# A change to a kernel

A Trainium2 kernel in raw Bass. Each change is traced through the code before it is run; then its result is given, and at the end why.

## The inputs

From the reference program:

~~~python
kernel_name = 'mk_decoder_preln_d1_seqx_r4_d9ed11'
~~~

The reference program's inputs, by name, type and shape:

~~~text
x: float32 [64, 128, 256]
ctx_1024: float32 [64, 128, 256]
L0_attn_qkv_w: float32 [256, 768]
L0_attn_qkv_b: float32 [768]
L0_attn_rq_w: float32 [256, 64]
L0_attn_rq_b: float32 [64]
L0_attn_rkv_w: float32 [256, 128]
L0_attn_rkv_b: float32 [128]
L0_attn_rout_w: float32 [64, 256]
L0_attn_rout_b: float32 [256]
L0_attn_out_w: float32 [256, 256]
L0_attn_out_b: float32 [256]
L0_attn_gl_w: float32 [16, 1]
L0_attn_gr_w: float32 [16, 1]
L0_xattn_Wq: float32 [256, 256]
L0_xattn_bq: float32 [256]
L0_xattn_Wk: float32 [256, 256]
L0_xattn_bk: float32 [256]
L0_xattn_Wv: float32 [256, 256]
L0_xattn_bv: float32 [256]
L0_xattn_gamma: float32 [256]
L0_xattn_beta: float32 [256]
L0_ffn_slot_init: float32 [64, 256]
L0_ffn_slot_scale: float32 [64, 1]
L0_ffn_w1: float32 [128, 512]
L0_ffn_b1: float32 [128]
L0_ffn_w2: float32 [64, 128]
L0_ffn_b2: float32 [64]
L0_ffn_gru_wih: float32 [768, 256]
L0_ffn_gru_whh: float32 [768, 256]
L0_ffn_gru_bih: float32 [768]
L0_ffn_gru_bhh: float32 [768]
L0_ffn_wv: float32 [256, 256]
L0_ffn_bv: float32 [256]
L0_ffn_wo: float32 [256, 256]
L0_ffn_bo: float32 [256]
L0_ffn_tau: float32 [1]
~~~

## The kernel

This version passes the check below. Parts that the changes do not touch are left out, as marked.

~~~python
from contextlib import ExitStack
import concourse.bass as bass
from concourse import mybir
F32 = mybir.dt.float32
BF16 = mybir.dt.bfloat16
ALU = mybir.AluOpType
ACT = mybir.ActivationFunctionType
AX = mybir.AxisListType
B, S, D = 64, 128, 256
C = D // 128
H, HD = 16, 16
LH, LAT = 4, S // 2
HW = 32
ONE = HD + 1
VW = H * (HD + 1)
NPAIR = B // 2
PT = 2 * S
# ... lines 18 to 38 left out
    def count(self, per, k):
        return self.i * (self.by * per) + (self.off * per + k)
    def turn(self, per, k):
        return self.i * (self.by // 2 * per) + (self.off // 2 * per + k)
def wait(eng, sem, value):
    if isinstance(value, int) and value <= 0:
        return
    eng.wait_ge(sem, value)
# ... lines 47 to 54 left out
def decoder(nc, a, out):
    with ExitStack() as ctx:
# ... lines 57 to 61 left out
        bank = [score_banks[:, b, :] for b in range(4)]
        side_banks = ctx.enter_context(nc.psum_tensor("side_banks", [128, 4, 512], F32))
# ... lines 64 to 112 left out
class CrossWeights:
    def __init__(self, nc, scope, sem):
# ... lines 115 to 119 left out
        self.w_v = sb("w_v_b", [128, C, D])
        self.b_v = sb("b_v_b", [128, D])
# ... lines 122 to 133 left out
def local_attention(nc, scope, sem, a, score_banks, side_banks, x_sb, ident, ident_bf, cross):
# ... lines 135 to 139 left out
    RV = LH * HD
# ... lines 141 to 144 left out
    w_v = sb("w_v", [128, C, VW + RV])
    b_v = sb("b_v", [128, VW + RV])
# ... lines 147 to 204 left out
    k_bank, q_bank, av_bank, back_bank = (side_banks[:, b, :] for b in range(4))
    v_bank, xT_bank, maxT_bank = (k_bank, q_bank), k_bank, av_bank
    lat_bank, latT_bank, lo_bank = av_bank, back_bank, (av_bank, back_bank)
    two_banks = side_banks[:, 0:2, :]
    mixT_bank, out_bank = back_bank, back_bank
# ... lines 210 to 220 left out
    q_filled, q_ready, k_filled, k_ready = s("q_filled"), s("q_ready"), s("k_filled"), s("k_ready")
    v_filled, v_ready = s("v_filled"), s("v_ready")
# ... lines 223 to 242 left out
    with nc.Block() as block:
        @block.sync
        def _(sp):
# ... lines 246 to 271 left out
            sp.dma_start(w_rout[HD:HD + 1, 0:D], a["attn_rout_b"].unsqueeze(0)).then_inc(out_loaded, 16)
# ... lines 273 to 280 left out
            sp.dma_start(cross.w_v[:], a["xattn_v_w"]).then_inc(cross_loaded, 16)
            for tile, src in ((cross.b_v, a["xattn_v_b"]), (cross.gamma, a["xattn_gamma"]), (cross.beta, a["xattn_beta"])):
# ... lines 283 to 289 left out
        def _(pe):
            def transpose_x(at):
                pe.wait_ge(xn_ready, at.count(1, 1))
                wait(pe, v_ready, at.count(2, -1))
                for tt in range(2):
                    for c in range(C):
                        mm = pe.transpose(xT_bank[:, c * PT + tt * S:c * PT + tt * S + S],
# ... lines 297 to 303 left out
            def project_k(at, e):
# ... lines 305 to 310 left out
                project(k_bank, e, 2).then_inc(k_filled, 1)
            def project_q(at, e):
                project(q_bank, e, 0).then_inc(q_filled, 1)
            def project_lat(at):
# ... lines 315 to 318 left out
                for c in range(C):
                    for tt in range(2):
                        half = slice(HALF * tt, HALF * tt + HALF)
                        pe.matmul(lat_bank[half, 256:384], w_lat[:, c, 0:HALF], xn_t[:, c, S * tt:S * tt + S],
# ... lines 323 to 328 left out
                for c in range(C):
                    mm = pe.matmul(lat_bank[:, 448:512], pooled[:, c, :], w_v[:, c, VW:],
                                   start=(c == 0), stop=(c == C - 1), skip_group_check=True)
                mm.then_inc(lat_filled, 1)
            def project_v(at, tt):
# ... lines 334 to 338 left out
                else:
                    pe.wait_ge(q_ready, at.count(1, 1))
                for c in range(C):
                    mm = pe.matmul(v_bank[tt][:, 0:VW], xn_t[:, c, S * tt:S * tt + S], w_v[:, c, 0:VW],
                                   start=(c == 0), stop=(c == C - 1), skip_group_check=True)
                mm.then_inc(v_filled, 1)
            def lat_scores(at):
# ... lines 346 to 348 left out
                pe.wait_ge(v_ready, at.count(2, 2))
# ... lines 350 to 362 left out
            def lat_values(at):
                pe.wait_ge(lT_ready, at.count(1, 1))
                pe.wait_ge(lat_ready, at.count(3, 3))
                pe.wait_ge(maxT_ready, at.count(2, 2))
                pe.sem_inc(pe_turn, 1)
                for tt in range(2):
                    half = slice(LAT * tt, LAT * tt + LAT)
                    for h in range(LH):
                        mm = pe.matmul(lo_bank[tt][HW * h:HW * h + HW, 0:128], rv_heads[at.par][half, h, :],
                                       lat_t[half, h, :], start=True, stop=True, skip_group_check=True)
                mm.then_inc(lo_filled, 1)
# ... lines 374 to 390 left out
            def scores(at, tt):
                if tt == 0:
                    pe.wait_ge(q_ready, at.count(1, 1))
# ... lines 394 to 404 left out
                for keys in range(2):
                    for e in range(2):
                        for i in range(4):
                            blocks = near_far(half(e), i)[:, :, 64:192].rearrange("p s (l k) -> p s l k", l=2)
                            pe.matmul(blocks[:, :, :, 32 * keys:32 * keys + 32], mask_to[group(i), keys, :],
                                      mask[group(i), keys, :, :].unsqueeze(1).to_broadcast([32, 2, 2, 32]),
                                      start=(keys == 0), stop=False, skip_group_check=True)
                for late in range(2):
                    for e in range(2):
                        for i in range(4):
                            mm = pe.matmul(near_far(half(e), i)[:, :, 128 * (1 - late):128 * (1 - late) + 64 * (1 + late)],
                                           q_f[at.par][group(i), e, S * tt + 64 * late:S * tt + 64 * late + 64],
                                           k_z[at.par][group(i), e, :, S * tt:S * tt + 64 * (1 + late)],
                                           start=False, stop=True, skip_group_check=True)
                mm.then_inc(sc_filled, 1)
            def max_transpose(at, tt):
# ... lines 421 to 427 left out
                pe.transpose(maxT_bank[:].bitcast(BF16)[:, 0:128], max_part[:, tt, :], ident_bf[:]).then_inc(maxT_filled, 1)
            def scores_t(at, tt):
# ... lines 430 to 433 left out
                toks = slice(S * tt, S * tt + S)
# ... lines 435 to 446 left out
            def values(at, tt):
                if tt == 0:
                    pe.wait_ge(v_ready, at.count(2, 2))
# ... lines 450 to 452 left out
                for h in range(H):
# ... lines 454 to 457 left out
                    mm = pe.matmul(av_bank[HW * j:HW * j + HW, 128 * g:128 * g + 128], v_heads[at.par][:, tt, h, :],
                                   probs_t[tt][:, 4 * g + slot_j, :], start=True, stop=True, skip_group_check=True)
                mm.then_inc(av_filled, 1)
            def back(at, tt):
# ... lines 462 to 466 left out
                for g in range(4):
                    mm = pe.transpose(back_bank[:, 128 * g:128 * g + 128], av_t[tt][:, g, :], ident[:])
# ... lines 469 to 484 left out
            def step(at):
                prev, old, following = at.back(), at.back(2), at.back(-1)
                if prev.real:
                    scores(prev, 0)
                if old.real:
                    back(old, 0)
                    remote_out(old)
                    values(old, 1)
                if prev.real:
                    scores(prev, 1)
                    max_transpose(prev, 0)
                if at.real:
                    project_k(at, 0)
                    project_k(at, 1)
                if old.real:
                    back(old, 1)
                if at.real:
                    project_q(at, 0)
                if prev.real:
                    scores_t(prev, 0)
                if at.real:
                    project_lat(at)
                    project_q(at, 1)
                if prev.real:
                    lat_transpose(prev)
                    max_transpose(prev, 1)
# ... lines 511 to 519 stand in the diff
                    transpose_x(following)
                if prev.real:
                    values(prev, 0)
                if old.real:
                    mix_transpose(old)
                if at.real:
                    lat_scores(at)
                if old.real:
                    project_out(old)
            pe.wait_ge(ident_made, 2)
            transpose_x(At(0, 0))
            pairs(pe, step, TAIL, ahead=1)
        @block.scalar
        def _(act):
            def copy_xn(at):
                act.wait_ge(xnT_filled, at.count(1, 1))
                wait(act, v_filled, at.count(2, 0))
                nc.scalar.activation(xn_t[:].rearrange("p c t -> p (c t)"), xT_bank[:],
                                     ACT.Copy).then_inc(xnT_ready, 1)
            def evac_k(at):
                act.wait_ge(k_filled, at.count(2, 2))
                wait(act, sct_filled, at.count(2, -2))
                if at.off == 0:
                    act.wait_ge(bias_made, 1)
                for half in range(2):
                    for e in range(2):
                        ins = nc.scalar.activation(k_z[at.par][:, e, half, :], k_bank[:, e * PT:e * PT + PT], ACT.Identity,
# ... lines 547 to 549 left out
            def evac_q(at):
                act.wait_ge(q_filled, at.count(2, 2))
                wait(act, sct_filled, at.count(2, -2))
                for e in range(2):
                    ins = nc.scalar.activation(q_f[at.par][:, e, :], q_bank[:, e * PT:e * PT + PT], ACT.Identity,
                                               bias=b_qk[:, e:e + 1])
                ins.then_inc(q_ready, 1)
# ... lines 557 to 561 left out
            def copy_lat_t(at):
                act.wait_ge(lT_filled, at.count(1, 1))
                wait(act, lo_filled, at.count(1, 0))
                nc.scalar.activation(lat_t[:].rearrange("p h t -> p (h t)"), latT_bank[:], ACT.Copy).then_inc(lT_ready, 1)
# ... lines 566 to 575 left out
            def copy_max(at, tt):
                act.wait_ge(maxT_filled, at.count(2, tt + 1))
                wait(act, sct_filled, at.count(2, tt - 1))
                nc.scalar.activation(max_t[:, tt, :], maxT_bank[:].bitcast(BF16)[:, 0:128],
# ... lines 580 to 586 left out
            def evac_av(at, tt):
                act.wait_ge(av_filled, at.count(2, tt + 1))
                wait(act, back_filled, at.count(2, tt - 1))
                nc.scalar.activation(av_t[tt][:].rearrange("p g t -> p (g t)"), av_bank[:],
# ... lines 591 to 596 left out
                act.wait_ge(mixT_filled, at.count(1, 1))
                wait(act, out_filled, at.count(1, 0))
                nc.scalar.activation(mix_t[:].rearrange("p t c n -> p (t c n)"), mixT_bank[:],
                                     ACT.Copy).then_inc(mixT_ready, 1)
            def by_group(w):
                return w[:].rearrange("p c g (hh d) -> p (c g) hh d", d=HD)
            def by_dim(w):
                return w[:].rearrange("p c g (d hh) -> p (c g) hh d", d=HD)
            def step(at):
                prev, old, following = at.back(), at.back(2), at.back(-1)
                if prev.real:
                    exp_lat(prev)
                if old.real:
                    copy_remote(old)
                    evac_av(old, 1)
                if prev.real:
                    copy_max(prev, 0)
                if at.real:
                    evac_k(at)
                if prev.real:
                    exp(prev, 0)
                if old.real:
# ... lines 619 to 628 stand in the diff
                if following.real:
                    copy_xn(following)
                if prev.real:
                    evac_av(prev, 0)
                if old.real:
                    copy_mix(old)
            copy_xn(At(0, 0))
            act.wait_ge(lat_loaded, 16)
            nc.scalar.activation(w_lat[:, :, HALF:], w_lat[:, :, HALF:], ACT.Copy, scale=0.5).then_inc(weights_made, 1)
            act.wait_ge(v_loaded, 16)
            nc.scalar.activation(w_v[:, :, VW:], raw_v[:, :, D:], ACT.Copy, scale=0.5).then_inc(weights_made, 1)
            nc.scalar.activation(w_v[:, :, 0:VW].rearrange("p c (h n) -> p c h n", n=HD + 1)[:, :, :, 0:HD],
                                 raw_v[:, :, 0:D].rearrange("p c (h n) -> p c h n", n=HD), ACT.Copy).then_inc(weights_made, 1)
            pairs(act, step, TAIL, ahead=1)
            act.wait_ge(cross_loaded, CROSS_LOADED)
            nc.scalar.activation(by_group(cross.w_qk), by_dim(raw_cross), ACT.Copy).then_inc(cross_made, 1)
            act.wait_ge(cross_made, 2)
        @block.vector
        def _(dve):
            def x_rows(at, tt):
                return x_sb[:, bass.ds(at.row + tt, 1), :].rearrange("p s d -> p (s d)")
            def x_pair(at):
# ... lines 651 to 672 left out
            def evac_lat(at):
# ... lines 674 to 676 left out
                nc.vector.scalar_tensor_tensor(rk_z[:], lat_bank[:, 384:448].unsqueeze(1).to_broadcast([128, LH, LAT]),
                                               b_lat[:, 1:2], head_rows[:].unsqueeze(2).to_broadcast([128, LH, LAT]),
                                               ALU.add, ALU.mult).then_inc(lat_ready, 1)
                wait(dve, lo_filled, at.count(1, -1))
                nc.vector.tensor_tensor(rv_heads[at.par][:, :, 0:HD], heads(lat_bank[:, 448:512], HD),
                                        heads(b_v[:, VW:], HD), ALU.add).then_inc(lat_ready, 1)
            def bias_v(at, tt):
                dve.wait_ge(v_filled, at.count(2, tt + 1))
                wait(dve, av_filled, at.count(2, -2))
                nc.vector.tensor_tensor(v_heads[at.par][:, tt, :, 0:HD + 1], heads(v_bank[tt][:, 0:VW], HD + 1),
                                        heads(b_v[:, 0:VW], HD + 1), ALU.add).then_inc(v_ready, 1)
            def lat_center(at):
                dve.wait_ge(ls_filled, at.count(1, 1))
                nc.vector.tensor_tensor(lat_masked[:].rearrange("p h t l -> p t h l"),
                                        two_banks[:, :, 0:LH * LAT].rearrange("p t (h l) -> p t h l", l=LAT),
                                        mask_lat[:].unsqueeze(1).to_broadcast([128, 2, LH, LAT]), ALU.add).then_inc(ls_step, 1)
# ... lines 693 to 697 left out
                nc.vector.tensor_tensor(lat_s[:].rearrange("p h t l -> p (h t) l"),
                                        lat_masked[:].rearrange("p h t l -> p (h t) l"),
                                        lat_max[:].rearrange("p h t -> p (h t)").unsqueeze(2)
                                        .to_broadcast([128, 2 * LH, LAT]), ALU.subtract).then_inc(ls_step, 1)
            def lat_norm(at):
# ... lines 703 to 709 left out
                nc.vector.scalar_tensor_tensor(lat_w[:].rearrange("p h t l -> p (h t) l"),
                                               lat_p[:].rearrange("p h t l -> p (h t) l"), lat_rows[:, 0:1],
                                               lat_inv[:].rearrange("p h t -> p (h t)").unsqueeze(2)
                                               .to_broadcast([128, 2 * LH, LAT]),
# ... lines 714 to 729 left out
            def normalise(at, tt):
                dve.wait_ge(back_filled, at.count(2, tt + 1))
                src = heads(back_bank[:], HW)
# ... lines 733 to 738 left out
                nc.vector.tensor_tensor(heads(attn[:, tt, :], HD), src[:, :, 0:HD],
                                        inv[:, tt, :].unsqueeze(2).to_broadcast([128, H, HD]),
# ... lines 741 to 755 left out
            def gate_columns():
                dve.wait_ge(v_loaded, 16)
                nc.vector.tensor_copy(heads(b_v[:, 0:VW], HD + 1)[:, :, 0:HD], heads(raw_bv[:, 0:D], HD)).then_inc(gates_step, 1)
                nc.vector.tensor_copy(b_v[:, VW:], raw_bv[:, D:]).then_inc(gates_step, 1)
                products = gate_terms[:].rearrange("p c (h n) -> p c h n", n=HD)
                by_l = gate_l[:].unsqueeze(1).unsqueeze(1)
                nc.vector.tensor_tensor(products[:, 0:2], raw_v[:, :, 0:D].rearrange("p c (h n) -> p c h n", n=HD),
                                        by_l.to_broadcast([128, 2, H, HD]), ALU.mult)
                nc.vector.tensor_tensor(products[:, 2:3], raw_bv[:, 0:D].rearrange("p (h n) -> p h n", n=HD).unsqueeze(1),
                                        by_l.to_broadcast([128, 1, H, HD]), ALU.mult).then_inc(made_terms, 1)
                dve.wait_ge(made_terms, 1)
                nc.vector.tensor_reduce(w_v[:, :, 0:VW].rearrange("p c (h n) -> p c h n", n=HD + 1)[:, :, :, HD],
                                        products[:, 0:2], AX.X, ALU.add).then_inc(gates_step, 1)
                nc.vector.tensor_reduce(heads(b_v[:, 0:VW], HD + 1)[:, :, HD], products[:, 2], AX.X,
                                        ALU.add).then_inc(gates_step, 1)
                dve.wait_ge(gates_step, 4)
            def remote_columns():
                dve.wait_ge(out_loaded, OUT_LOADED)
                nc.vector.tensor_tensor(heads(gate_terms[:, 3, :], HD), heads(w_rout[:, 0:D], HD),
                                        gate_r[:].unsqueeze(1).to_broadcast([128, H, HD]), ALU.mult).then_inc(gates_step, 1)
                dve.wait_ge(gates_step, 5)
                nc.vector.tensor_reduce(w_rout[:, D:], heads(gate_terms[:, 3, :], HD), AX.X, ALU.add).then_inc(gates_step, 1)
            def step(at):
                prev, old = at.back(), at.back(2)
                following, second = at.back(-1), at.back(-2)
# ... lines 781 to 794 left out
                if following.real:
                    x_scale(following)
                if old.real:
                    gate_value(old)
                if at.real:
                    bias_v(at, 0)
# ... lines 801 to 803 left out
                if at.real:
                    bias_v(at, 1)
                if second.real:
                    x_moments()
                if following.real:
                    pool_tokens(following)
# ... lines 810 to 838 left out
            nc.vector.tensor_tensor(b_k[:], b_qk[:, 2:4].unsqueeze(1).to_broadcast([128, 2, 2]),
                                    cross.row_half[:].unsqueeze(2).to_broadcast([128, 2, 2]), ALU.mult).then_inc(bias_made, 1)
# ... lines 841 to 846 left out
            nc.vector.tensor_copy(cross.slot_rows[:], cross.row_slot[:].unsqueeze(2).to_broadcast([128, 4, 128])).then_inc(zeroed, 1)
# ... lines 848 to 851 left out
            nc.vector.tensor_copy(mask_to[:, 1, 0:32], cross.diagonal[:, 0:1].to_broadcast([128, 32])).then_inc(zeroed, 1)
            nc.vector.tensor_copy(mask_to[:, 1, 32:64], cross.diagonal[:]).then_inc(zeroed, 1)
            nc.vector.tensor_copy(cross.mask_to[:, 1, 0:32], cross.diagonal[:, 31:32].to_broadcast([128, 32])).then_inc(zeroed, 1)
# ... lines 855 to 866 left out
            nc.vector.tensor_tensor(cross.b_k[:], cross.b_qk[:, 2:4].unsqueeze(1).to_broadcast([128, 2, 2]),
                                    cross.row_half[:].unsqueeze(2).to_broadcast([128, 2, 2]), ALU.mult).then_inc(cross_made, 1)
            dve.wait_ge(cross_made, 2)
        @block.gpsimd
        def _(pool):
# ... lines 872 to 885 left out
            def bias_x(at):
# ... lines 887 to 889 left out
                nc.gpsimd.tensor_tensor(x_bias[:], x_pair(at), b_out[:].unsqueeze(1).to_broadcast([128, 2, D]),
# ... lines 891 to 896 left out
            def mix(at):
                pool.wait_ge(mix_step, at.count(2, 1))
                pool.wait_ge(gate_ready, at.count(1, 1))
                nc.gpsimd.tensor_tensor(gated[:].rearrange("p t (h n) -> p (t h) n", n=HD),
                                        less[:].rearrange("p t (h n) -> p (t h) n", n=HD),
                                        gate[:].rearrange("p t h -> p (t h)").unsqueeze(2)
                                        .to_broadcast([128, 2 * H, HD]), ALU.mult).then_inc(mix_step, 1)
# ... lines 904 to 959 left out
def cross_attention(nc, scope, sem, a, score_banks, bank, x_sb, ident, ident_bf, cross, slot_weights):
# ... lines 961 to 969 left out
    out_stats = sb("out_stats", [128, 2, 6])
    out_moments = sb("out_moments", [128, 2, 2])
    out_var_eps = sb("out_var_eps", [128, 2])
    out_rstd = sb("out_rstd", [128, 2])
    xn = sb("xn", [128, 2, D])
    xn_t = sb("xn_t", [128, C, PT])
    ctx_t = sb("ctx_t", [128, C, PT])
    q_f = [sb(f"q_f{i}", [128, 2, PT]) for i in range(2)]
    k_z = [sb(f"k_z{i}", [128, 2, 2, PT]) for i in range(2)]
    v_raw = sb("v_raw", [128, 2, D])
    v_heads = [sb(f"v_heads{i}", [128, 2, H, HW]) for i in range(2)]
    q_tok = [sb(f"q_tok{i}", [128, 2, D]) for i in range(2)]
    neg_max = sb("neg_max", [128, 2, H])
    max_part = sb("max_part", [128, 2, 128], BF16)
    max_t = sb("max_t", [128, 2, 128], BF16)
    probs_t = [sb(f"probs_t{i}", [128, H, 128]) for i in range(2)]
    av_t = [sb(f"av_t{i}", [128, 4, 128]) for i in range(2)]
    sums = sb("sums", [128, 2, H])
    inv = sb("inv", [128, 2, H])
    attn = sb("attn", [128, 2, D])
    summed = sb("summed", [128, 2, D])
    normed = sb("normed", [128, 2, D])
    scaled = sb("scaled", [128, 2, D])
    shifted = sb("shifted", [128, 2, D])
    k_bank, q_bank, av_bank, back_bank = bank[4:8]
    v_bank, ctxT_bank, xT_bank, maxT_bank, qT_bank = k_bank, k_bank, q_bank, av_bank, back_bank
    all_scores = score_banks[:, :, 0:384].rearrange("p b (s k) -> p b s k", s=2)
    set_up = s("set_up")
    ctx_loaded = [s(f"ctx_loaded{i}") for i in range(2)]
    ln_step, ln_eps, ln_scaled, xn_ready = s("ln_step"), s("ln_eps"), s("ln_scaled"), s("xn_ready")
    xnT_filled, xnT_ready, ctxT_filled, ctxT_ready = s("xnT_filled"), s("xnT_ready"), s("ctxT_filled"), s("ctxT_ready")
    q_filled, q_ready, k_filled, k_ready = s("q_filled"), s("q_ready"), s("k_filled"), s("k_ready")
    v_filled, v_ready, v_relu = s("v_filled"), s("v_ready"), s("v_relu")
    qT_filled, qT_ready = s("qT_filled"), s("qT_ready")
    sc_filled, max_done, max_step = s("sc_filled"), s("max_done"), s("max_step")
    maxT_filled, maxT_ready = s("maxT_filled"), s("maxT_ready")
    sct_filled, exp_done, masked = s("sct_filled"), s("exp_done"), s("masked")
    av_filled, av_ready, back_filled = s("av_filled"), s("av_ready"), s("back_filled")
    sum_step, attn_ready, sum_ready = s("sum_step"), s("attn_ready"), s("sum_ready")
    norm_step, norm_eps, norm_scaled, norm_ready = s("norm_step"), s("norm_eps"), s("norm_scaled"), s("norm_ready")
    shift_step, x_done = s("shift_step"), s("x_done")
    pool_turn, pe_turn = cross.pool_turn, cross.pe_turn
    source = a["ctx"].rearrange("s p d -> p s d")
    TAIL = 3
    def more(at):
        return not isinstance(at.i, int) or at.off + 1 < NPAIR
    with nc.Block() as block:
        @block.sync
        def _(sp):
            def load(at):
                wait(sp, ctxT_filled, at.count(1, -1))
                wait(sp, ctx_loaded[at.par], at.turn(16, 0))
                sp.dma_start(ctx_in[at.par][:], source[:, bass.ds(at.row, 2), :]).then_inc(ctx_loaded[at.par], 16)
            def step(at):
                if at.back(-2).real:
                    load(at.back(-2))
            load(At(0, 0))
            load(At(0, 1))
            slot_weights.load(sp)
            pairs(sp, step, TAIL, ahead=1)
            sp.wait_ge(slot_weights.loaded, slot_weights.all_loaded)
        @block.tensor
        def _(pe):
            def transpose_x(at):
                pe.wait_ge(xn_ready, at.count(1, 1))
                wait(pe, q_ready, at.count(1, 0))
                for tt in range(2):
                    for c in range(C):
                        mm = pe.transpose(xT_bank[:, c * PT + tt * S:c * PT + tt * S + S],
                                          xn[:, tt, 128 * c:128 * c + 128], ident[:])
# ... lines 1040 to 1046 stand in the diff
                                          ctx_in[at.par][:, tt, 128 * c:128 * c + 128], ident[:])
                mm.then_inc(ctxT_filled, 1)
            def project(dst, e, first, src):
                for c in range(C):
                    mm = pe.matmul(dst[:, e * PT:e * PT + PT], cross.w_qk[:, c, first + e, :], src[:, c, :],
                                   start=(c == 0), stop=(c == C - 1), skip_group_check=True)
                return mm
            def project_k(at, e):
                if e == 0:
                    pe.wait_ge(ctxT_ready, at.count(1, 1))
                project(k_bank, e, 2, ctx_t).then_inc(k_filled, 1)
            def project_q(at, e):
                if e == 0:
                    pe.wait_ge(xnT_ready, at.count(1, 1))
                project(q_bank, e, 0, xn_t).then_inc(q_filled, 1)
            def project_v(at, tt):
                if tt == 0:
                    pe.wait_ge(k_ready, at.count(1, 1))
                for c in range(C):
                    mm = pe.matmul(v_bank[:, D * tt:D * tt + D], ctx_t[:, c, S * tt:S * tt + S], cross.w_v[:, c, :],
                                   start=(c == 0), stop=(c == C - 1), skip_group_check=True)
                mm.then_inc(v_filled, 1)
            def transpose_q(at):
                pe.wait_ge(q_ready, at.count(1, 1))
                wait(pe, attn_ready, at.count(2, -2))
                for tt in range(2):
                    for e in range(2):
                        mm = pe.transpose(qT_bank[:, D * tt + 128 * e:D * tt + 128 * e + 128],
                                          q_f[at.par][:, e, S * tt:S * tt + S], ident[:])
                mm.then_inc(qT_filled, 1)
            def group(i):
                return slice(32 * i, 32 * i + 32)
            def half(i):
                return slice(64 * i, 64 * i + 64)
            def near_far(rows, i):
                return score_banks[rows, i, 0:384].rearrange("p (s k) -> p s k", s=2)
            def slot(i, j):
                return score_banks[:, i, 128 * j:128 * j + 128]
            def scores(at, tt):
                if tt == 0:
                    pe.wait_ge(q_ready, at.count(1, 1))
                    pe.wait_ge(k_ready, at.count(1, 1))
                else:
                    pe.wait_ge(max_done, at.count(2, 1))
                    pe.sem_inc(pe_turn, 1)
                if tt == 0:
                    wait(pe, exp_done, at.count(2, 0))
                    pe.sem_inc(pe_turn, 1)
                for keys in range(2):
                    for e in range(2):
                        for i in range(4):
                            blocks = near_far(half(e), i)[:, :, 64:192].rearrange("p s (l k) -> p s l k", l=2)
                            pe.matmul(blocks[:, :, :, 32 * keys:32 * keys + 32], cross.mask_to[group(i), keys, :],
                                      cross.mask[group(i), keys, :, :].unsqueeze(1).to_broadcast([32, 2, 2, 32]),
                                      start=(keys == 0), stop=False, skip_group_check=True)
                for late in range(2):
                    for e in range(2):
                        for i in range(4):
                            mm = pe.matmul(near_far(half(e), i)[:, :, 128 * (1 - late):128 * (1 - late) + 64 * (1 + late)],
                                           q_f[at.par][group(i), e, S * tt + 64 * late:S * tt + 64 * late + 64],
                                           k_z[at.par][group(i), e, :, S * tt:S * tt + 64 * (1 + late)],
                                           start=False, stop=True, skip_group_check=True)
                mm.then_inc(sc_filled, 1)
            def max_transpose(at, tt):
# ... lines 1111 to 1115 left out
                pe.transpose(maxT_bank[:].bitcast(BF16)[:, 0:128], max_part[:, tt, :], ident_bf[:]).then_inc(maxT_filled, 1)
            def scores_t(at, tt):
# ... lines 1118 to 1121 left out
                toks = slice(S * tt, S * tt + S)
# ... lines 1123 to 1134 left out
            def values(at, tt):
                if tt == 0:
                    pe.wait_ge(v_relu, at.count(1, 1))
# ... lines 1138 to 1140 left out
                for h in range(H):
# ... lines 1142 to 1145 left out
                    mm = pe.matmul(av_bank[HW * j:HW * j + HW, 128 * g:128 * g + 128], v_heads[at.par][:, tt, h, :],
                                   probs_t[tt][:, 4 * g + slot_j, :], start=True, stop=True, skip_group_check=True)
                mm.then_inc(av_filled, 1)
            def back(at, tt):
# ... lines 1150 to 1154 left out
                for g in range(4):
                    mm = pe.transpose(back_bank[:, 128 * g:128 * g + 128], av_t[tt][:, g, :], ident[:])
                mm.then_inc(back_filled, 1)
            def step(at):
                prev, old, following = at.back(), at.back(2), at.back(-1)
# ... lines 1160 to 1162 left out
                    back(old, 0)
                if at.real:
                    project_k(at, 0)
                if old.real:
                    values(old, 1)
                if prev.real:
                    scores(prev, 1)
                    max_transpose(prev, 0)
                if old.real:
                    back(old, 1)
                if at.real:
                    project_k(at, 1)
                    project_q(at, 0)
                if prev.real:
                    scores_t(prev, 0)
                if at.real:
                    project_q(at, 1)
                    project_v(at, 0)
                if prev.real:
                    max_transpose(prev, 1)
                    scores_t(prev, 1)
                if at.real:
                    project_v(at, 1)
                    transpose_q(at)
                if following.real:
                    transpose_x(following)
                    transpose_ctx(following)
                if prev.real:
                    values(prev, 0)
            pe.wait_ge(set_up, 4)
            transpose_ctx(At(0, 0))
            transpose_x(At(0, 0))
            pairs(pe, step, TAIL, ahead=1)
        @block.scalar
        def _(act):
            def copy_xn(at):
                act.wait_ge(xnT_filled, at.count(1, 1))
                wait(act, q_filled, at.count(2, 0))
                nc.scalar.activation(xn_t[:].rearrange("p c t -> p (c t)"), xT_bank[:],
                                     ACT.Copy).then_inc(xnT_ready, 1)
            def copy_ctx(at):
                act.wait_ge(ctxT_filled, at.count(1, 1))
                wait(act, v_filled, at.count(2, 0))
                nc.scalar.activation(ctx_t[:].rearrange("p c t -> p (c t)"), ctxT_bank[:],
                                     ACT.Copy).then_inc(ctxT_ready, 1)
            def evac_k(at):
                act.wait_ge(k_filled, at.count(2, 2))
                wait(act, sct_filled, at.count(2, -2))
                for half in range(2):
                    for e in range(2):
                        ins = nc.scalar.activation(k_z[at.par][:, e, half, :], k_bank[:, e * PT:e * PT + PT], ACT.Relu,
                                                   bias=cross.b_k[:, half, e:e + 1],
                                                   scale=cross.row_half[:, half:half + 1])
                ins.then_inc(k_ready, 1)
            def evac_q(at):
                act.wait_ge(q_filled, at.count(2, 2))
                wait(act, sct_filled, at.count(2, -2))
                for e in range(2):
                    ins = nc.scalar.activation(q_f[at.par][:, e, :], q_bank[:, e * PT:e * PT + PT], ACT.Relu,
# ... lines 1222 to 1228 stand in the diff
            def copy_q_tok(at):
                act.wait_ge(qT_filled, at.count(1, 1))
                wait(act, sum_ready, at.count(1, -1))
                for tt in range(2):
                    ins = nc.scalar.activation(
                        q_tok[at.par][:, tt, :].rearrange("p (r e n) -> p e r n", e=2, n=HD),
                        qT_bank[:, D * tt:D * tt + D].rearrange("p (e r n) -> p e r n", e=2, n=HD), ACT.Copy)
                ins.then_inc(qT_ready, 1)
            def copy_max(at, tt):
                act.wait_ge(maxT_filled, at.count(2, tt + 1))
                wait(act, sct_filled, at.count(2, tt - 1))
                nc.scalar.activation(max_t[:, tt, :], maxT_bank[:].bitcast(BF16)[:, 0:128],
                                     ACT.Copy).then_inc(maxT_ready, 1)
            def exp(at, tt):
                act.wait_ge(sct_filled, at.count(2, tt + 1))
                wait(act, av_filled, at.count(2, tt - 1))
                nc.scalar.activation(probs_t[tt][:].rearrange("p h q -> p (h q)"),
                                     score_banks[:].rearrange("p b n -> p (b n)"), ACT.Exp,
                                     scale=SCALE).then_inc(exp_done, 1)
            def evac_av(at, tt):
                act.wait_ge(av_filled, at.count(2, tt + 1))
                wait(act, back_filled, at.count(2, tt - 1))
                nc.scalar.activation(av_t[tt][:].rearrange("p g t -> p (g t)"), av_bank[:],
                                     ACT.Copy).then_inc(av_ready, 1)
            def step(at):
                prev, old, following = at.back(), at.back(2), at.back(-1)
                if old.real:
                    evac_av(old, 1)
                if prev.real:
                    copy_max(prev, 0)
                if at.real:
                    evac_k(at)
                if prev.real:
                    exp(prev, 0)
                    copy_max(prev, 1)
                if at.real:
                    evac_q(at)
                if prev.real:
                    exp(prev, 1)
                if at.real:
                    copy_q_tok(at)
                    relu_v(at)
                if following.real:
                    copy_xn(following)
                    copy_ctx(following)
                if prev.real:
                    evac_av(prev, 0)
            copy_ctx(At(0, 0))
            copy_xn(At(0, 0))
            pairs(act, step, TAIL, ahead=1)
        @block.vector
        def _(dve):
            def x_rows(at, tt):
                return x_sb[:, bass.ds(at.row + tt, 1), :].rearrange("p s d -> p (s d)")
            def norm_stats(src, stats, step):
                for tt in range(2):
                    ins = nc.vector.bn_stats(stats[:, tt, :], src(tt))
                ins.then_inc(step, 1)
            def norm_moments(moments, stats, step):
                for tt in range(2):
                    ins = nc.vector.bn_aggr(moments[:, tt, :], stats[:, tt, :])
                ins.then_inc(step, 1)
            def norm_scale(src, dst, moments, rstd, done):
                for tt in range(2):
                    ins = nc.vector.tensor_scalar(dst[:, tt, :], src(tt), moments[:, tt, 0:1], rstd[:, tt:tt + 1],
                                                  ALU.subtract, ALU.mult)
                ins.then_inc(done, 1)
            def x_stats(at):
                norm_stats(lambda tt: x_rows(at, tt), stats, ln_step)
            def x_moments():
                norm_moments(moments, stats, ln_step)
            def x_scale(at):
                dve.wait_ge(ln_scaled, at.count(1, 1))
                wait(dve, xnT_filled, at.count(1, 0))
                norm_scale(lambda tt: x_rows(at, tt), xn, moments, rstd, xn_ready)
            def row_max(at, tt):
                dve.wait_ge(sc_filled, at.count(2, tt + 1))
                for late in range(2):
                    ins = nc.vector.tensor_reduce(neg_max[:, tt, :].rearrange("p (i s l) -> p i s l", i=4, s=2)[:, :, :, late],
                                                  all_scores[:, :, :, 128 * (1 - late):128 * (1 - late) + 64 * (1 + late)],
                                                  AX.X, ALU.max, negate=True)
                ins.then_inc(max_done, 1)
            def max_parts(at, tt):
                dve.wait_ge(max_done, at.count(2, tt + 1))
                wait(dve, maxT_filled, at.count(2, tt - 1))
                parts = max_part[:, tt, :].rearrange("p (i u j) -> p u i j", i=4, j=4)
                src = neg_max[:, tt, :].rearrange("p (i j) -> p i j", j=4)
# ... lines 1316 to 1326 stand in the diff
                nc.vector.tensor_scalar(sums[:, tt, :], src[:, :, ONE], 1e-30, None, ALU.max).then_inc(sum_step, 1)
                dve.wait_ge(sum_step, at.count(4, 2 * tt + 1))
                nc.vector.reciprocal(inv[:, tt, :], sums[:, tt, :]).then_inc(sum_step, 1)
                dve.wait_ge(sum_step, at.count(4, 2 * tt + 2))
                wait(dve, sum_ready, at.count(1, 0))
                nc.vector.tensor_tensor(attn[:, tt, :].rearrange("p (h n) -> p h n", n=HD), src[:, :, 0:HD],
                                        inv[:, tt, :].unsqueeze(2).to_broadcast([128, H, HD]),
                                        ALU.mult).then_inc(attn_ready, 1)
            def sum_stats(at):
                dve.wait_ge(sum_ready, at.count(1, 1))
                norm_stats(lambda tt: summed[:, tt, :], out_stats, norm_step)
            def sum_moments():
                norm_moments(out_moments, out_stats, norm_step)
            def out_scale(at):
                dve.wait_ge(norm_scaled, at.count(1, 1))
                wait(dve, x_done, at.count(1, 0))
                norm_scale(lambda tt: summed[:, tt, :], normed, out_moments, out_rstd, norm_ready)
            def step(at):
                prev, old, older = at.back(), at.back(2), at.back(3)
                following, second = at.back(-1), at.back(-2)
                if prev.real:
                    row_max(prev, 0)
                    max_parts(prev, 0)
                if old.real:
                    normalise(old, 0)
                if older.real:
                    out_scale(older)
                if prev.real:
                    row_max(prev, 1)
                    max_parts(prev, 1)
                if old.real:
                    normalise(old, 1)
                if following.real:
                    x_scale(following)
                if old.real:
                    sum_stats(old)
                if second.real:
                    x_stats(second)
                    dve.wait_ge(ln_step, second.count(2, 1))
# ... lines 1366 to 1372 stand in the diff
                    x_moments()
            for i in range(2):
                nc.vector.memset(v_heads[i][:], 0.0).then_inc(set_up, 1)
            nc.vector.memset(max_part[:], 0.0).then_inc(set_up, 1)
            dve.wait_ge(set_up, 3)
            for i in range(2):
                ins = nc.vector.memset(v_heads[i][:, :, :, ONE:ONE + 1], 1.0)
            ins.then_inc(set_up, 1)
            for k in range(2):
                x_stats(At(0, k))
                dve.wait_ge(ln_step, 2 * k + 1)
                x_moments()
                if k == 0:
                    x_scale(At(0, 0))
            pairs(dve, step, TAIL, ahead=1)
        @block.gpsimd
        def _(pool):
            def x_pair(at):
                return x_sb[:, bass.ds(at.row, 2), :]
            def one_over_deviation(at, moments, var_eps, rstd, step, with_eps, done):
                pool.wait_ge(step, at.count(2, 2))
                nc.gpsimd.tensor_tensor(var_eps[:], moments[:, :, 1], cross.eps[:], ALU.add).then_inc(with_eps, 1)
                pool.wait_ge(with_eps, at.count(1, 1))
# ... lines 1396 to 1412 left out
            def scale_normed(at):
                pool.wait_ge(norm_ready, at.count(1, 1))
                nc.gpsimd.tensor_tensor(scaled[:], normed[:], cross.gamma[:].unsqueeze(1).to_broadcast([128, 2, D]),
                                        ALU.mult).then_inc(shift_step, 1)
                pool.wait_ge(shift_step, at.count(2, 1))
                nc.gpsimd.tensor_tensor(shifted[:], scaled[:], cross.beta[:].unsqueeze(1).to_broadcast([128, 2, D]),
# ... lines 1419 to 1438 left out
def slots(nc, scope, sem, a, out, bank, x_sb, ident, w):
# ... lines 1440 to 1498 left out
    with nc.Block() as block:
        @block.vector
        def _(dve):
# ... lines 1502 to 1508 left out
            nc.vector.tensor_copy(bv_cols[:], w.bv[:].unsqueeze(2).to_broadcast([128, C, 128])).then_inc(prep_v, 1)
# ... lines 1510 to 1577 left out
    with nc.Block() as block:
# ... lines 1579 to 1589 left out
        def _(pe):
# ... lines 1591 to 1598 left out
            def route(at):
                pe.wait_ge(hid_ready, at.count(1, 1))
                wait(pe, logit_ready, at.count(1, 0))
                for tt in range(2):
                    mm = pe.matmul(logit_bank[:, SLOTS * tt:SLOTS * tt + SLOTS], h_t[:, S * tt:S * tt + S], w.w2[:],
                                   start=True, stop=True, skip_group_check=True)
                mm.then_inc(logit_filled, 1)
            def transpose_x(at):
                pe.wait_ge(xn_ready, at.count(1, 1))
                wait(pe, xnT_ready, at.count(1, 0))
                for tt in range(2):
                    for c in range(C):
                        mm = pe.transpose(tr_bank[:, c * PT + tt * S:c * PT + tt * S + S],
# ... lines 1612 to 1709 left out
        def _(dve):
# ... lines 1711 to 1739 left out
            def route_logits(at):
                dve.wait_ge(logit_filled, at.count(1, 1))
                wait(dve, exp_ready, at.count(1, 0))
                nc.vector.scalar_tensor_tensor(logits[:], logit_bank[:, 0:2 * SLOTS].rearrange("p (t n) -> p t n", t=2),
                                               inv_tau[:, 0:1], w.b2[:].unsqueeze(1).to_broadcast([128, 2, SLOTS]),
# ... lines 1745 to 1793 left out
            def step(at):
                following, second = at.back(-1), at.back(-2)
                norms = at.real and following.real
                routed, fed, updated, given = (at.back(k) for k in (1, 2, 3, 4))
                if norms:
                    dve.wait_ge(ln_step, following.count(2, 1))
# ... lines 1800 to 1810 left out
                if at.real and second.real:
                    dve.wait_ge(ln_step, following.count(2, 2))
# ... lines 1813 to 1818 left out
                if norms:
                    norm_scale(following)
# ... lines 1821 to 1836 left out
        def _(pool):
# ... lines 1838 to 1852 left out
            def bias_x(at):
                wait(pool, y_ready, at.count(1, 0))
                nc.gpsimd.tensor_tensor(x_bias[:], x_sb[:, bass.ds(at.row, 2), :],
                                        w.b_o[:].unsqueeze(1).to_broadcast([128, 2, D]), ALU.add).then_inc(xb_ready, 1)
# ... lines 1857 to 1867 left out
def kernel(**inputs):
# ... lines 1869 to 1920 left out
    out = nc.dram_tensor("out", (B, S, D), mb.dt.float32, kind="ExternalOutput").ap()
    decoder(nc, args, out)
    return run_bass_kernel_spmd(nc, [arrays], core_ids=[0]).results[0]["out"]
~~~

## The check

Each version is built for the chip and then run in the instruction-level simulator with its race detector on. The run must end, and the outputs must be finite and agree with the reference within bounds. A version can fail by a data race, a semaphore race, a deadlock, NaN or inf, wrong values, a read of memory that it has not written, or a refusal by the build. The simulator fills memory that was never written with NaN and refuses most reads of bytes that still belong to an earlier tile. The race detector takes semaphore waits and drains, with what follows from them, as order. Queue order serves between TensorE's matmuls and transposes, except in the row-tile case below; on another engine it does not order a compute instruction's write after an earlier compute instruction's read, whatever the distance. It also counts as data races, when nothing orders them, two engines on one PSUM bank and 32-partition quadrant, reads included; two matmuls from different row tiles of one tiling mode into one bank and quadrant; and two Pool instructions in which different Q7 cores both read or both write the same 16 partitions, the cores being counted from each operand's start partition. A wait on an engine's compute instruction covers its earlier compute instructions. Most reads of SBUF or PSUM bytes last written under another tensor's name are refused, padding included.

## Change 1, to the kernel above

~~~diff
--- before.py
+++ after.py
@@ -511,9 +511,8 @@
                 if at.real:
                     project_v(at, 0)
                 if prev.real:
+                    lat_values(prev)
                     scores_t(prev, 1)
-                if prev.real:
-                    lat_values(prev)
                 if at.real:
                     project_v(at, 1)
                 if following.real:
@@ -619,10 +618,9 @@
                     gate_tanh(old)
                 if prev.real:
                     copy_max(prev, 1)
+                    copy_lat_t(prev)
                 if at.real:
                     evac_q(at)
-                if prev.real:
-                    copy_lat_t(prev)
                 if prev.real:
                     copy_lat_out(prev)
                     exp(prev, 1)
@@ -1040,7 +1038,7 @@
                 mm.then_inc(xnT_filled, 1)
             def transpose_ctx(at):
                 pe.wait_ge(ctx_loaded[at.par], at.turn(16, 16))
-                wait(pe, v_ready, at.count(1, 0))
+                wait(pe, v_ready, at.count(2, 0))
                 for tt in range(2):
                     for c in range(C):
                         mm = pe.transpose(ctxT_bank[:, c * PT + tt * S:c * PT + tt * S + S],
@@ -1222,7 +1220,7 @@
                                                bias=cross.b_qk[:, e:e + 1])
                 ins.then_inc(q_ready, 1)
             def relu_v(at):
-                act.wait_ge(v_ready, at.count(1, 1))
+                act.wait_ge(v_ready, at.count(2, 2))
                 wait(act, av_filled, at.count(2, -2))
                 nc.scalar.activation(v_heads[at.par][:, :, :, 0:HD], v_raw[:].rearrange("p t (h n) -> p t h n", n=HD),
                                      ACT.Relu).then_inc(v_relu, 1)
@@ -1316,11 +1314,11 @@
                 nc.vector.tensor_copy(parts[:, 0], src).then_inc(max_step, 1)
                 dve.wait_ge(max_step, at.count(4, 2 * tt + 1))
                 nc.vector.tensor_tensor(parts[:, 1], src, parts[:, 0], ALU.subtract).then_inc(max_step, 1)
-            def bias_v(at):
-                dve.wait_ge(v_filled, at.count(2, 2))
-                wait(dve, v_relu, at.count(1, 0))
-                nc.vector.tensor_tensor(v_raw[:], v_bank[:].rearrange("p (t d) -> p t d", t=2),
-                                        cross.b_v[:].unsqueeze(1).to_broadcast([128, 2, D]), ALU.add).then_inc(v_ready, 1)
+            def bias_v(at, tt):
+                dve.wait_ge(v_filled, at.count(2, tt + 1))
+                if tt == 0:
+                    wait(dve, v_relu, at.count(1, 0))
+                nc.vector.tensor_tensor(v_raw[:, tt, :], v_bank[:, D * tt:D * tt + D], cross.b_v[:], ALU.add).then_inc(v_ready, 1)
             def normalise(at, tt):
                 dve.wait_ge(back_filled, at.count(2, tt + 1))
                 src = back_bank[:].rearrange("p (h n) -> p h n", n=HW)
@@ -1366,7 +1364,8 @@
                 if old.real:
                     dve.wait_ge(norm_step, old.count(2, 1))
                 if at.real:
-                    bias_v(at)
+                    bias_v(at, 0)
+                    bias_v(at, 1)
                 if old.real:
                     sum_moments()
                 if second.real:
~~~

### Trace

1. The hunks, in order.
 - PE step, local: `lat_values(prev)` moves ahead of `scores_t(prev, 1)`. It touches av_bank and back_bank (as `lo_bank`), `lat_t`, `rv_heads`, `lo_filled` and `pe_turn`.
 - ACT step, local: `copy_lat_t(prev)` moves ahead of `evac_q(at)`. It touches back_bank (as `latT_bank`), `lat_t` and `lT_ready`.
 - `transpose_ctx`, cross: the wait on `v_ready` goes from count(1, 0) to count(2, 0). Bank: `ctxT_bank` = k_bank.
 - `relu_v`, cross: the wait goes from count(1, 1) to count(2, 2). Reads `v_raw`.
 - `bias_v`, cross: split by `tt`; half of `v_bank`, half of `v_raw`, one `v_ready` increment per half.
 - DVE step, cross: two calls in place of one.

2. Local, ACT order: can `copy_lat_t(prev)` block something that `lat_transpose(prev)` needs? ACT now runs `copy_max(prev, 1)`, `copy_lat_t(prev)`, `evac_q(at)`. PE issues `lat_transpose(prev)` and then `max_transpose(prev, 1)`. `copy_max(prev, 1)` already waits for `maxT_filled` from the later of those two, and TensorE matmuls complete in order, so `lT_filled` has arrived by then. The other wait, `wait(act, lo_filled, at.count(1, 0))`, needs for prev = p the value p, which is `lat_values(p-1)` of the step before. For p = 0 it is skipped; for p = 5 it needs 5. No new blocker arises.

3. Local, PE order: does `lat_values(prev)` wait on anything that now follows it? It waits on `lT_ready` p+1, `lat_ready` 3p+3 and `maxT_ready` 2p+2. The first and third come from ACT ahead of `evac_q(at)` and `exp(prev, 1)`. `copy_max(prev, 1)` waits `sct_filled` 2p, already reached by the preceding pair's second `scores_t`. `lat_ready` 3p+3 is `evac_lat(p)`, called for the pair when it was `at`. None needs `scores_t(prev, 1)`, so there is no cycle in these lines.

4. Local, banks: who else is on av_bank or back_bank when `lat_values` starts writing? back_bank held latT, whose reader has signalled `lT_ready`. av_bank held maxT, whose reader has signalled `maxT_ready`. `project_lat(at)` also wrote av_bank columns 256:512 earlier in the step, read by DVE `evac_lat(at)`. `max_transpose(prev, 1)` writes the same bank before `lat_values` in both orders, and its waits are in lines 421 to 427, left out. The move does not bring `lat_values` ahead of that write. `scores_t` writes the score banks, not these.

5. Local, coverage lost by the swap: `lT_ready` used to imply `evac_q(at)` done. The later `project_v(at, 1)` states `pe.wait_ge(q_ready, at.count(1, 1))` itself. `lo_filled` used to imply `scores_t(prev, 1)`. The cross version of `exp` shows its own `sct_filled` wait; the local body is left out. `max_t`, `k_z` and `q_f` rewrites each carry their own `sct_filled` wait. Nothing printed loses its order.

6. Cross, counts of `v_ready`: two increments per pair. After pair 0 it is 2, after pair 1 it is 4, after the last pair (31) it is 64. `transpose_ctx(p+1)` waits 2(p+1), both halves of pair p; `transpose_ctx(At(0, 0))` gets 0 and skips. `relu_v(p)` waits 2p+2, so the whole of `v_raw` is written. Both thresholds agree with the increments, which come from one engine.

7. Cross, `v_raw` reuse: `bias_v(at, 0)` waits `v_relu` p, so `relu_v(p-1)` has finished reading both halves. `bias_v(at, 1)` has no such wait but follows on the same DVE queue, where the sequencer has already passed that wait. Closed. Shapes: output [128, 256], `v_bank[:, 256*tt:256*tt+256]`, `cross.b_v` [128, 256]. One PSUM input, one SBUF input, fp32, starting at partition 0; legal for VectorE.

8. Cross, the bank itself: in local attention `v_bank` is the pair `(k_bank, q_bank)`. Here `v_bank` is `k_bank` alone, since `v_bank, ctxT_bank, xT_bank, maxT_bank, qT_bank = k_bank, k_bank, q_bank, av_bank, back_bank`. `project_v(at, 0)` writes columns 0:256 and `project_v(at, 1)` writes columns 256:512 of one 2 KiB bank, on all 128 partitions. The old `bias_v` waited `v_filled` 2p+2, so both writes were over. The new `bias_v(at, 0)` waits only 2p+1. Can it read while `project_v(at, 1)` writes?

9. First the PE side. `project_v` has `if tt == 0: pe.wait_ge(k_ready, ...)` and no wait for tt = 1. At step 0, prev is not real, so PE issues `project_q(0, 1)`, `project_v(0, 0)`, `project_v(0, 1)` back to back, with nothing about `v_ready`. In a middle step, `max_transpose(prev, 1)` and `scores_t(prev, 1)` stand between. Their waits are partly left out, but at step 0 they do not run, so they cannot help there.

10. Then the DVE side at step 0. Before `bias_v(0, 0)` come `x_scale(1)`, which waits `ln_scaled` and `xnT_filled` 1 (the prologue's `transpose_x(0)`), then `x_stats(2)` and its `ln_step` wait. None follows from `project_v(0, 1)`; that matmul's only signal is `v_filled` reaching 2, first awaited by `bias_v(0, 1)`. So the DVE read of k_bank and the PE write of k_bank are ordered in neither direction. The columns are disjoint, but the Trainium skill's PSUM page says a TensorE write and a VectorE read in one bank and quadrant collide even at disjoint columns. The check counts that as a data race.

11. Weighing. The local swap and the renumbered thresholds hold on the printed lines. Splitting `bias_v` drops the wait that kept DVE off k_bank until the second projection was over, and step 0 already shows the pair unordered. No deadlock or build refusal comes before it. The forecast is a PSUM bank conflict between `bias_v(at, 0)` and `project_v(at, 1)`, reported as a data race.

Verdict before the run: it fails with a data race (chance of passing: 4 in 100).

### Result

The version failed with a data race.

~~~text
PsumBankConflict: PSUM bank conflict (core 0): DVE READ(side_banks) and the earlier PE WRITE(side_banks) both use PSUM bank 4, partitions 0-31, and nothing orders them: the earlier instruction is PE instruction #7060 and engine DVE is only synchronized with PE instructions through #7058.
Prior Instruction I-4125 :  PE Matmult out=[dt.float32@side_banks_set+256:[[2048, 128], [1, 256]]] in=[dt.float32@w_v_b_set+256:[[512, 128], [1, 256]], dt.float32@c_ctx_t_set+384:[[512, 128], [1, 128]]] start_tensor_calc=False stop_tensor_calc=True tile_size=(128, 128) tile_position=(0, 0)  update:S[c_v_filled]++1
Current Instruction I-6412 : DVE TensorTensor wait:S[c_v_filled]>=1 out=[dt.float32@c_v_raw_set:[[512, 128], [1, 256]]] in=[dt.float32@side_banks_set:[[2048, 128], [1, 256]], dt.float32@b_v_b_set:[[256, 128], [1, 256]]] op=AluOpType.add  update:S[c_v_ready]++1
~~~

## Trying a fix

Steps 8 to 10 found it: DVE's half-0 read waits `c_v_filled`>=1, covering PE through #7058, while #7060, the second projection, writes columns 256:512 of bank 4. Separate banks keep the early first half; `q_bank` then needs `q_ready` before the projection and `v_ready` before `transpose_x`.

~~~diff
--- before.py
+++ after.py
@@ -991,5 +991,5 @@
     shifted = sb("shifted", [128, 2, D])
     k_bank, q_bank, av_bank, back_bank = bank[4:8]
-    v_bank, ctxT_bank, xT_bank, maxT_bank, qT_bank = k_bank, k_bank, q_bank, av_bank, back_bank
+    v_bank, ctxT_bank, xT_bank, maxT_bank, qT_bank = (k_bank, q_bank), k_bank, q_bank, av_bank, back_bank
     all_scores = score_banks[:, :, 0:384].rearrange("p b (s k) -> p b s k", s=2)
     set_up = s("set_up")
@@ -1032,4 +1032,5 @@
                 pe.wait_ge(xn_ready, at.count(1, 1))
                 wait(pe, q_ready, at.count(1, 0))
+                wait(pe, v_ready, at.count(2, 0))
                 for tt in range(2):
                     for c in range(C):
@@ -1061,6 +1062,8 @@
                 if tt == 0:
                     pe.wait_ge(k_ready, at.count(1, 1))
+                else:
+                    pe.wait_ge(q_ready, at.count(1, 1))
                 for c in range(C):
-                    mm = pe.matmul(v_bank[:, D * tt:D * tt + D], ctx_t[:, c, S * tt:S * tt + S], cross.w_v[:, c, :],
+                    mm = pe.matmul(v_bank[tt][:, 0:D], ctx_t[:, c, S * tt:S * tt + S], cross.w_v[:, c, :],
                                    start=(c == 0), stop=(c == C - 1), skip_group_check=True)
                 mm.then_inc(v_filled, 1)
@@ -1319,5 +1322,5 @@
                 if tt == 0:
                     wait(dve, v_relu, at.count(1, 0))
-                nc.vector.tensor_tensor(v_raw[:, tt, :], v_bank[:, D * tt:D * tt + D], cross.b_v[:], ALU.add).then_inc(v_ready, 1)
+                nc.vector.tensor_tensor(v_raw[:, tt, :], v_bank[tt][:, 0:D], cross.b_v[:], ALU.add).then_inc(v_ready, 1)
             def normalise(at, tt):
                 dve.wait_ge(back_filled, at.count(2, tt + 1))
~~~

The first bias reads `k_bank` while the second projection writes `q_bank`. `evac_q` has left `q_bank` by the new `q_ready` wait, and `transpose_x(following)` waits for both biases, 2(p+1). The new risk is deadlock: `transpose_q` and `transpose_ctx` already awaited these counts just afterwards, and `x_scale(following)` needs only the previous transpose. Left-out uses of `v_bank`, or a fault hidden until now in the local moves, remain possible but unlikely. Chance of passing: 87 in 100.

The patched version passed the check.

The run confirms that two banks clear the conflict and that no second fault shows; it was not on a chip. The patch cures the fault and keeps the split. It gives up the overlap of `transpose_x(following)` with `bias_v` and that of `project_v(at, 1)` with `evac_q(at)`, and `transpose_ctx` still waits for both halves, though `k_bank` needs only the first. "Needs only the previous transpose" is false: `x_scale` also has `dve.wait_ge(ln_scaled, at.count(1, 1))`.

## Why change 1 failed

Before the change, the undivided `bias_v` waited for `v_filled` at count(2, 2), so both projections were over before DVE read the bank. The deciding rule is on the PSUM page of the Trainium skill: a chip would be harmed when the two overlap, since a TensorE write and a VectorE read in one bank and quadrant raise `PSUM_COLLISION` and spoil the read, disjoint columns included.

The trace in hindsight. The forecast was right, and for the right cause. Steps 8 to 10 decided it, and they hold.

The patched version keeps the local reorder and passes, which settles under the check the doubts of steps 2 to 5; those rested partly on left-out lines, such as the waits of `max_transpose` and of the local `exp`. Step 9 also met left-out waits but avoided them by taking step 0, where those calls do not run.

To carry over. When one PSUM evacuation is split into halves with a lower wait for the first, check whether the second half's matmuls write the same bank and quadrant with nothing else ordering them against the first read; disjoint columns do not separate any two of TensorE, VectorE and ScalarE.
